# A change to a kernel

A Trainium2 kernel in raw Bass. Each change is traced through the code before it is run; then its result is given, and at the end why.

## The inputs

From the reference program:

~~~python
kernel_name = 'mk_gnn_preln_d2_gnn_r8_da5cb5'
_drawn_inputs = setup_inputs
def setup_inputs(seed: int=0):
    np.random.seed(seed)
    _w = jnp.asarray
    def _rec_inputs():
        import jax
        import jax.numpy as jnp
        _gk = jax.random.key(seed)
        x = -0.0001006 + 1 * jax.random.normal(jax.random.fold_in(_gk, 1), (6250, 96), jnp.float32)
        src = jax.random.randint(jax.random.fold_in(_gk, 2), (100000,), 0, 6250, jnp.int32)
        dst = jnp.minimum((6250 * jax.random.uniform(jax.random.fold_in(_gk, 3), (100000,)) ** 2.0).astype(jnp.int32), 49999)
        _o = jnp.argsort(dst, stable=True)
        src = src[_o]
        dst = dst[_o]
        return (x, src, dst)
    x, src, dst = _rec_inputs()
    def _L0_gnn_setup():
        import jax, jax.numpy as jnp
        import numpy as np
        N_NODES = 6250
        N_EDGES = 100000
        IN_FEATS = 96
        OUT_FEATS = 96
        EPS = 1e-08
        key = jax.random.key(seed)
        k1, k2, k3, k4, k5 = jax.random.split(key, 5)
        feat = jax.random.normal(k1, (N_NODES, IN_FEATS), dtype=jnp.float32)
        src = jax.random.randint(k2, (N_EDGES,), 0, N_NODES, dtype=jnp.int32)
        dst = jax.random.randint(k3, (N_EDGES,), 0, N_NODES, dtype=jnp.int32)
        edge_index = jnp.stack([src, dst], axis=0)
        gain = float(np.sqrt(2.0))
        bound = gain * float(np.sqrt(6.0 / (IN_FEATS + OUT_FEATS)))
        W_self = jax.random.uniform(k4, (OUT_FEATS, IN_FEATS), minval=-bound, maxval=bound, dtype=jnp.float32)
        W_neigh = jax.random.uniform(k5, (OUT_FEATS, IN_FEATS), minval=-bound, maxval=bound, dtype=jnp.float32)
        return {'feat': feat, 'edge_index': edge_index, 'W_self': W_self, 'W_neigh': W_neigh}
    _L0_gnn_all = _L0_gnn_setup()
    _L0_gnn_in = {k: v for k, v in _L0_gnn_all.items() if k in ('W_self', 'W_neigh')}
    del _L0_gnn_all
    def _L1_gnn_setup():
        import jax, jax.numpy as jnp
        import numpy as np
        N_NODES = 6250
        N_EDGES = 100000
        D_MODEL = 96
        HEADS = 4
        key = jax.random.key(seed)
        ks = jax.random.split(key, 6)
        scale = 1.0 / np.sqrt(D_MODEL)
        return {'embeds': jax.random.normal(ks[0], (N_NODES, D_MODEL), dtype=jnp.float32), 'qW': jax.random.normal(ks[1], (D_MODEL, D_MODEL), dtype=jnp.float32) * scale, 'kW': jax.random.normal(ks[2], (D_MODEL, D_MODEL), dtype=jnp.float32) * scale, 'vW': jax.random.normal(ks[3], (D_MODEL, D_MODEL), dtype=jnp.float32) * scale, 'rows': jax.random.randint(ks[4], (N_EDGES,), 0, N_NODES, dtype=jnp.int32), 'cols': jax.random.randint(ks[5], (N_EDGES,), 0, N_NODES, dtype=jnp.int32)}
    _L1_gnn_all = _L1_gnn_setup()
    _L1_gnn_in = {k: v for k, v in _L1_gnn_all.items() if k in ('qW', 'kW', 'vW')}
    del _L1_gnn_all
    return {'x': x, 'src': src, 'dst': dst, 'L0_gnn_W_self': _L0_gnn_in['W_self'], 'L0_gnn_W_neigh': _L0_gnn_in['W_neigh'], 'L1_gnn_qW': _L1_gnn_in['qW'], 'L1_gnn_kW': _L1_gnn_in['kW'], 'L1_gnn_vW': _L1_gnn_in['vW']}
def setup_inputs(seed=0):
    import zlib
    import numpy as np
    out = dict(_drawn_inputs(seed))
    spreads = {}
    factors = {}
    for name, (base, spread) in spreads.items():
        noise = np.random.default_rng([zlib.crc32(name.encode()), seed]).standard_normal(out[name].shape)
        drawn = base * np.exp(spread * noise) if base else spread * noise
        out[name] = jnp.asarray(drawn.astype(out[name].dtype))
    for name, factor in factors.items():
        out[name] = (out[name] * factor).astype(out[name].dtype)
    return out
~~~

## The kernel

This version passes the check below. Parts that the changes do not touch are left out, as marked.

~~~python
import concourse.bass as bass
from concourse import mybir
from contextlib import ExitStack
P = 128
N_NODES = 6250
N_EDGES = 100000
D = 96
HEADS = 4
DH = D // HEADS
EPS_LN = 1e-5
EPS = 1e-8
NB = -(-N_NODES // P)
NPAD = NB * P
TAIL = N_NODES - (NB - 1) * P
BLK = -(-(-(-N_EDGES // P)) // P)
GT = 4
# ... lines 17 to 37 stand in the diff
MID, LOW = D + 1, 2 * D + 1
W1 = D + HEADS
NT7 = 7
STEPS7 = NB // NT7
LOADS = ((0, 2), (2, 5), (5, STEPS7))
HALF = 512
assert NB <= NEXT and GT * 6 <= 24 and NB % NT7 == 0 and max(TILES0, TILES1) <= 2 * HALF
class Bucketing:
    def __init__(self, name, sem, key, other, unit_shift, units, lists, unit_bucket):
        self.key, self.other = key, other
        self.unit_shift, self.units, self.tiles = unit_shift, units, (units << unit_shift) // P
        self.other_idx, self.local = lists
        self.unit_bucket = unit_bucket
        self.step = sem(f"s_{name}_step")
        self.counts = sem(f"s_{name}_counts")
        self.totals = sem(f"s_{name}_totals")
# ... lines 54 to 59 stand in the diff
        self.hot_rows = sem(f"s_{name}_hot_rows")
        self.hot_tiles = sem(f"s_{name}_hot_tiles")
        self.code_rows = sem(f"s_{name}_code_rows")
        self.scattered = sem(f"s_{name}_scattered")
        self.code = sem(f"s_{name}_code")
        self.lists = sem(f"s_{name}_lists")
def gnn_program(nc, x, src, dst, w_self, w_neigh, qw, kw, vw, h_table, kv_table, out):
    f32, i32, f16, bf16 = mybir.dt.float32, mybir.dt.int32, mybir.dt.float16, mybir.dt.bfloat16
# ... lines 68 to 70 left out
    with ExitStack() as ctx:
        def sb(name, shape, dt):
            return ctx.enter_context(nc.sbuf_tensor(name, shape, dt))
        def sem(name):
            return ctx.enter_context(nc.semaphore(name))
        iota_h = sb("iota_h", [P, TILES0], f16)
        iota_f = sb("iota_f", [P, P], f32)
# ... lines 78 to 80 left out
        ident = sb("ident", [P, P], f32)
        before = sb("before", [P, P], f32)
        ones = sb("ones", [P, P], f32)
        ones_h = sb("ones_h", [P, 1], f16)
        zeros_h = sb("zeros_h", [P, P], f16)
        eps_col = sb("eps_col", [P, 1], f32)
        w_rows = sb("w_rows", [D, 2, D], f32)
        w_in = sb("w_in", [D, 2, D], f32)
# ... lines 89 to 96 stand in the diff
        units_f = sb("units_f", [P, NB], f32)
        units_end = sb("units_end", [P, NB], f32)
# ... lines 99 to 107 stand in the diff
        local1 = sb("local1", [P, TILES1 + AHEAD], f32)
        window = sb("window", [1, 2, 2 * P], i32)
        bucket1 = sb("bucket1", [1, TILES1], i32)
# ... lines 111 to 115 left out
        parts = sb("parts", [P, NB, SPLIT], bf16)
        stat = sb("stat", [P, NB], f32)
        stat2 = sb("stat2", [P, NB], f32)
        acc = sb("acc", [P, NB + 1, W1], f32)
# ... lines 120 to 129 left out
        flat = lambda t: t.rearrange("p a f -> p (a f)")
# ... lines 131 to 133 left out
        iota_i = flat3(msg[:, :, :, :])[:, 2 * BLK * P:2 * BLK * P + TILES0].bitcast(i32)
        msg0 = flat3(msg[:, :, :, :])[:, 0:RING * GT * SPLIT // 2].bitcast(bf16).rearrange("p (r g f) -> p r g f", r=RING, g=GT)
        hot0 = flat3(hot[:, :, :, :]).bitcast(bf16).rearrange("p (r g e) -> p r g e", r=RING, g=GT)
        mean_t = flat3(hot[:, :, :, :])[0:D, 0:2 * NT7 * P].rearrange("p (k t e) -> p k t e", k=2, t=NT7)
        kv_stage = flat3(msg[:, :, :, :])[:, 0:4 * NT7 * D].rearrange("p (k t f) -> p k t f", k=2, t=NT7)
        CPAD = COLS + 2 * CC
# ... lines 140 to 145 stand in the diff
        psB = ctx.enter_context(nc.psum_tensor("psB", [P, 2 * HALF], f32))
        psC = ctx.enter_context(nc.psum_tensor("psC", [P, 2 * HALF], f32))
        psD = ctx.enter_context(nc.psum_tensor("psD", [P, 2 * HALF], f32))
        BK0 = Bucketing("bk0", sem, edge_dst, edge_src, 9, GROUPS0, (idx0, local0), window[:, 0, :])
        BK1 = Bucketing("bk1", sem, edge_src, edge_dst, 7, TILES1, (idx1, local1), bucket1[:, :])
# ... lines 151 to 153 left out
        s_x_in = [sem(f"s_x_in{i}") for i in range(len(LOADS))]
        s_w_in = sem("s_w_in")
        s_iota = sem("s_iota")
        s_const = sem("s_const")
        s_dve = sem("s_dve")
# ... lines 159 to 161 left out
        s_w_t = sem("s_w_t")
        s_w_ready = sem("s_w_ready")
# ... lines 164 to 173 left out
        s_parts = sem("s_parts")
        s_h_table = sem("s_h_table")
# ... lines 176 to 190 left out
        s_node_t = sem("s_node_t")
        s_node_t_in = sem("s_node_t_in")
# ... lines 193 to 198 stand in the diff
        s_residual = sem("s_residual")
        s_kv_table = [sem(f"s_kv_table{i}") for i in range(2)]
# ... lines 201 to 213 left out
        def wait(eng, semaphore, value):
            if not isinstance(value, int) or value > 0:
                eng.wait_ge(semaphore, value)
        def rounds(eng, count, step):
            for n in range(RING):
                step(n, n)
            with eng.Fori(1, count // RING) as i:
# ... lines 221 to 232 left out
        bank = lambda ps, k: ps[:, k * HALF:(k + 1) * HALF]
        halves = lambda n: ((0, HALF), (HALF, n)) if n > HALF else ((0, n),)
        tiles_of_step = lambda i: slice(i * NT7, (i + 1) * NT7)
        PER = HALF // D
        A, B, C = A_GROUPS, A_GROUPS + B_GROUPS, RAW_GROUPS
        @block.sync
        def _(sp):
# ... lines 240 to 261 left out
            sp.dma_start(w_rows[:, 0, :], w_self).then_inc(s_w_in, 16)
            sp.dma_start(w_rows[:, 1, :], w_neigh).then_inc(s_w_in, 16)
            for k, w in enumerate((qw, kw, vw)):
                sp.dma_start(w_qkv[:, k * D:(k + 1) * D], w).then_inc(s_w_in, 16)
# ... lines 266 to 268 left out
            for a, b in LOADS:
                sp.wait_ge(s_parts, b)
                sp.dma_start(by_tile(h_table[a * NT7 * P:b * NT7 * P, :]), parts[:, a * NT7:b * NT7, :]).then_inc(s_h_table, 16)
            for i in range(STEPS7):
                sp.wait_ge(s_kv_low, i + 1)
                sp.wait_ge(s_kv_high, i + 1)
# ... lines 275 to 283 left out
            sp.wait_ge(s_h_table, 16 * len(LOADS))
# ... lines 285 to 288 left out
        def _(pool):
            nc.gpsimd.iota(iota_part_i[:, :], [[0, 1]], base=0, channel_multiplier=1).then_inc(s_iota, 1)
            nc.gpsimd.iota(iota_i, [[1, TILES0]], base=0, channel_multiplier=0).then_inc(s_iota, 1)
            goal = pool.alloc_register("staged_goal")
            def gather(staged, gathered, lo, hi, table, rows):
                with pool.Fori(lo // RING, hi // RING):
                    for u in range(RING):
                        pool.wait_ge(staged, goal)
                        pool.reg_add(goal, goal, 1)
                        for g in range(GT):
                            nc.gpsimd.indirect_dma_start(
                                rows[:, u, g, :], None, table,
                                bass.IndirectOffsetOnAxis(ap=idx_stage[:, u, g:g + 1], axis=0)).then_inc(gathered[u], 16)
            def low_part(k, i, low):
                t = tiles_of_step(i)
                pool.wait_ge(s_mid, k * STEPS7 + i + 1)
                nc.gpsimd.tensor_tensor(parts[:, t, low:low + D], work[:, t, :], parts[:, t, low - D:low], ALU.subtract).then_inc(s_parts, 1)
            for i in range(STEPS7):
                low_part(0, i, LOW)
            pool.wait_ge(s_h_table, 16 * len(LOADS))
# ... lines 309 to 313 left out
            for i in range(STEPS7):
                t = tiles_of_step(i)
                pool.wait_ge(s_h, STEPS7 + i + 1)
                nc.gpsimd.tensor_tensor(xs[:, t, :], xs[:, t, :], h[:, t, :], ALU.add).then_inc(s_residual, 1)
# ... lines 318 to 325 left out
        def _(act):
# ... lines 327 to 330 left out
            def deviation(k):
                act.wait_ge(s_var, (k + 1) * STEPS7)
                nc.scalar.activation(stat[:, :], stat2[:, :], ACT.Sqrt, bias=eps_col[:, :], scale=1.0 / D).then_inc(s_sd, 1)
            def mid_part(k, i, mid):
                act.wait_ge(s_rest, k * STEPS7 + i + 1)
                copy(parts[:, tiles_of_step(i), mid:mid + D], work[:, tiles_of_step(i), :]).then_inc(s_mid, 1)
            def stage_cols(b, m, slot):
                copy(cols_stage[:, slot, :, :], cols[:, bass.ds(m * CC, CC), :]).then_inc(b.cols_staged, 1)
            def code_chunk(b, m, slot):
# ... lines 340 to 342 left out
                for c in range(CC):
                    for part in range(2):
                        last = nc.scalar.mul(code_row[:, slot % 2, c, part, :], hot_row[:, slot % 2, c, :],
                                             cols_stage[:, slot, c, 2 + part:3 + part])
# ... lines 347 to 351 left out
            def code_steps(b, m, slot):
                code_chunk(b, m, slot)
                copy(cols_stage[:, (slot + 2) % 4, :, :], cols[:, bass.ds(m * CC + 2 * CC, CC), :]).then_inc(b.cols_staged, 1)
            def stage_lists(idx, local, n, u, staged):
                copy(loc_stage[:, u, :], local[:, bass.ds(n * GT, GT)])
                copy(idx_stage[:, u, :], idx[:, bass.ds(n * GT, GT)]).then_inc(staged, 1)
# ... lines 358 to 364 left out
            for i in range(STEPS7):
                act.wait_ge(s_h, i + 1)
                copy(parts[:, tiles_of_step(i), 0:D], h[:, tiles_of_step(i), :]).then_inc(s_high, 1)
# ... lines 368 to 373 stand in the diff
                with act.Fori(0, CHUNKS // 4) as i:
                    for c in range(4):
                        code_steps(BK0, i * 4 + c, c)
                act.wait_ge(BK0.lists, 1)
# ... lines 378 to 380 left out
            with act.Fori(0, B // RING) as i:
                for u in range(RING):
                    restage0(i * RING + u, u)
            start_codes(BK1)
            with act.Fori(B // RING, C // RING) as i:
                for u in range(RING):
                    n = i * RING + u
                    for c in range(C_CHUNKS):
                        code_steps(BK1, (n - B) * C_CHUNKS + c, (C_CHUNKS * u + c) % 4)
                    restage0(n, u)
            with act.If_ne(r, 0):
                with act.Fori(C // RING, GROUPS0 // RING) as i:
# ... lines 393 to 395 left out
            for i in range(STEPS7 + 2):
                if i < STEPS7:
                    act.wait_ge(s_node_t, i + 1)
                    wait(act, s_dense, i - 1)
                    copy(node_t[:, i % 2, :, :], transposed(psA))
# ... lines 401 to 404 left out
            def h1_t_out(i):
                act.wait_ge(s_node_t, STEPS7 + i + 1)
                wait(act, s_kv_made, i - 1)
                copy(node_t[:, i % 2, :, :], transposed(psA)).then_inc(s_node_t_in, 1)
            h1_t_out(0)
            for i in range(STEPS7):
                if i + 1 < STEPS7:
                    h1_t_out(i + 1)
                act.wait_ge(s_q_made, i + 1)
# ... lines 414 to 420 stand in the diff
                    last = copy(kv_stage[:, i % 2, 2 * k:2 * k + 2, :], bank(psC, k)[:, 0:4 * D].rearrange("p (t f) -> p t f", f=2 * D))
                last.then_inc(s_kv_low, 1)
                mid_part(1, i, D)
            act.wait_ge(BK1.lists, 1)
            for n in range(RING):
                stage_lists(idx1, local1, n, n, s_staged1)
            def hot_t_out(n, u):
                act.wait_ge(s_hot_t, n + 1)
                wait(act, s_q_edge, n - 1)
                copy(hot_t[:, u % 2, :, :], bank(psA, u % 2).rearrange("p (g e) -> p g e", g=GT)).then_inc(s_hot_t_in, 1)
            def attend_step(n, u):
                act.wait_ge(s_clipped, n + 1)
                wait(act, s_summed1, n - 1)
# ... lines 434 to 442 left out
        def _(dve):
            V = nc.vector
            chain = [0]
            def link(ins, semaphore=s_dve, count=chain):
                count[0] = count[0] + 1
                ins.then_inc(semaphore, 1)
                dve.wait_ge(semaphore, count[0])
            V.memset(raw[:, :, BLK - 1, :], -1).then_inc(s_raw_set, 1)
            V.memset(xs[:, NB - 1, :], 0.0).then_inc(s_x_set, 1)
            V.memset(ones[:, :], 1.0)
# ... lines 453 to 455 left out
            V.memset(parts[:, :, D:MID], 1.0)
            V.memset(parts[:, :, SPLIT - 1:SPLIT], 0.0)
# ... lines 458 to 465 left out
            link(V.tensor_copy(iota_f[:, :], iota_i[:, 0:P]))
            V.tensor_copy(iota_b[:, :], iota_i[:, 0:2 * P])
            V.tensor_copy(iota_h[:, :], iota_i[:, :])
            V.tensor_scalar(before[:, :], iota_f[:, :], iota_part[:, :], None, ALU.is_gt)
            V.tensor_scalar(ident[:, :], iota_f[:, :], iota_part[:, :], None, ALU.is_equal).then_inc(s_const, 1)
            over = lambda ap: ap.unsqueeze(2).to_broadcast([P, NT7, D])
            def row_sum(k, i):
                V.tensor_reduce(stat[:, tiles_of_step(i)], xs[:, tiles_of_step(i), :], X, ALU.add).then_inc(s_row_sum, 1)
            def centre(k, i):
                t = tiles_of_step(i)
                dve.wait_ge(s_row_sum, k * STEPS7 + i + 1)
                V.scalar_tensor_tensor(work[:, t, :], over(stat[:, t]), -1.0 / D, xs[:, t, :], ALU.mult, ALU.add).then_inc(s_centred, 1)
            def variance(k, i):
                t = tiles_of_step(i)
                dve.wait_ge(s_squared, k * STEPS7 + i + 1)
                V.tensor_reduce(stat2[:, t], h[:, t, :], X, ALU.add).then_inc(s_var, 1)
            def inverse_deviation(k):
                dve.wait_ge(s_sd, k + 1)
                V.reciprocal(stat2[:, :], stat[:, :]).then_inc(s_rstd, 1)
                dve.wait_ge(s_rstd, k + 1)
            def normalise(i):
                t = tiles_of_step(i)
                V.scalar_tensor_tensor(h[:, t, :], work[:, t, :], 0.0, over(stat2[:, t]), ALU.max, ALU.mult).then_inc(s_h, 1)
# ... lines 489 to 492 left out
            tile_ends = base[:, 0:2 * BLK].rearrange("p (k b) -> p k b", k=2)
            filled = scan[:, 0:BLK * P].rearrange("p (b e) -> p b e", b=BLK)
            V.tensor_reduce(tile_ends[:, 0, :], dsts, X, ALU.max)
            link(V.tensor_scalar(filled, dsts, 0.0, float(2 * NPAD), ALU.is_lt, ALU.mult))
            link(V.tensor_tensor(filled, filled, dsts, ALU.add))
            V.tensor_reduce(tile_ends[:, 1, :], filled, X, ALU.min).then_inc(s_tile_ends, 1)
# ... lines 499 to 506 stand in the diff
            gi_max, gi_min = ints[0:BLK, G:2 * G], ints[0:BLK, 0:G]
            V.tensor_reduce(g_max, psD[0:BLK, 0:P].rearrange("p (g t) -> p g t", t=GT), X, ALU.max)
            link(V.tensor_reduce(g_min, psD[0:BLK, P:2 * P].rearrange("p (g t) -> p g t", t=GT), X, ALU.min))
            V.tensor_copy(gi_max, g_max)
            link(V.tensor_copy(gi_min, g_min))
            V.tensor_scalar(gi_max, gi_max, 7, None, ALU.arith_shift_right)
            link(V.tensor_scalar(gi_min, gi_min, 7, None, ALU.arith_shift_right))
            link(V.tensor_scalar(gi_min, gi_min, NB - 1.0, None, ALU.min))
            link(V.tensor_tensor(g_max, gi_max, gi_min, ALU.subtract))
            V.tensor_scalar(gi_max, g_max, 0.0, None, ALU.is_gt).then_inc(s_windows, 1)
            link(V.tensor_reduce(g_min[:, 0:1], g_max, X, ALU.max))
            V.tensor_scalar(g_span, g_min[:, 0:1], 1.0, None, ALU.is_gt).then_inc(s_windows, 1)
            dve.wait_ge(s_window_all, 1)
            V.tensor_scalar(slow[:, :], psD[0:1, HALF:HALF + 1], 1.0, None, ALU.mult).then_inc(s_wide, 1)
            dve.wait_ge(s_window_row, 32)
            V.tensor_copy(scan[0:1, 0:BLK * G], window[0:1, 0, 0:BLK * G]).then_inc(s_window_f, 1)
            V.scalar_tensor_tensor(window[0:1, 0, 0:BLK * G], window[0:1, 1, 0:BLK * G], float(NEXT), window[0:1, 0, 0:BLK * G], ALU.mult, ALU.add)
            V.tensor_scalar(idx0[:, 0:RAWT], edge_src[:, 0:RAWT], 0.0, None, ALU.max)
            dve.wait_ge(s_window_all, 2)
            V.scalar_tensor_tensor(
                local0[:, 0:RAWT].rearrange("p (g t) -> p g t", t=GT),
                psD[:, 0:RAW_GROUPS].unsqueeze(2).to_broadcast([P, RAW_GROUPS, GT]), -float(P),
                edge_dst[:, 0:RAWT].rearrange("p (g t) -> p g t", t=GT), ALU.mult, ALU.add).then_inc(s_lists0, 1)
            for i in range(STEPS7 + 3):
                for c, (a, b) in enumerate(LOADS):
                    if i == a:
                        dve.wait_ge(s_x_in[c], 32 if b == STEPS7 else 16)
                if i < STEPS7:
                    row_sum(0, i)
                if 1 <= i <= STEPS7:
# ... lines 537 to 542 stand in the diff
                if i + 1 < STEPS7:
                    normalise(i + 1)
                t = tiles_of_step(i)
                dve.wait_ge(s_high, i + 1)
                V.tensor_tensor(work[:, t, :], h[:, t, :], parts[:, t, 0:D], ALU.subtract).then_inc(s_rest, 1)
            def codes(b, do):
                keys, others = b.key[:, 0:COLS], b.other[:, 0:COLS]
                w, wi = scan[:, 0:COLS], ints[:, 0:COLS]
                do(V.tensor_copy(wi, keys))
                do(V.tensor_scalar(wi, wi, 7, None, ALU.arith_shift_right))
                do(V.tensor_copy(bucket[:, :], wi))
                do(V.tensor_copy(wi, others))
                do(V.tensor_scalar(wi, wi, 10, None, ALU.arith_shift_right))
                do(V.tensor_copy(position[:, :], wi))
                do(V.scalar_tensor_tensor(w, position[:, :], -1024.0, others, ALU.mult, ALU.add))
                do(V.tensor_scalar(cols[:, 0:COLS, 3], w, 1.0 / 1024.0, None, ALU.mult))
                do(V.scalar_tensor_tensor(w, bucket[:, :], -float(P), keys, ALU.mult, ALU.add))
# ... lines 560 to 568 stand in the diff
                do(V.tensor_scalar(units_i[:, :], psD[:, NB:2 * NB], float((1 << b.unit_shift) - 1), None, ALU.add))
                do(V.tensor_scalar(units_i[:, :], units_i[:, :], b.unit_shift, None, ALU.arith_shift_right))
                do(V.tensor_copy(units_f[:, :], units_i[:, :]))
                V.tensor_tensor_scan(units_end[:, :], ones[:, 0:NB], units_f[:, :], 0.0, ALU.mult, ALU.add).then_inc(b.units_end, 1)
                dve.wait_ge(b.units_end, 1)
                do(V.tensor_tensor(base[:, :], units_end[:, :], units_f[:, :], ALU.subtract))
                do(V.scalar_tensor_tensor(base[:, :], base[:, :], float(1 << b.unit_shift), psD[:, 0:NB], ALU.mult, ALU.add))
                dve.wait_ge(b.end_t, 1)
                do(V.tensor_copy(end_col[0:NB, :], psD[0:NB, HALF:HALF + 1]))
                V.tensor_scalar(past_end[0:NB, 0:b.units], iota_h[0:NB, 0:b.units], end_col[0:NB, :], None, ALU.is_ge).then_inc(b.past_end, 1)
# ... lines 579 to 590 stand in the diff
                do(V.tensor_copy(wi, position[:, :]))
                do(V.tensor_scalar(wi, wi, 7, None, ALU.arith_shift_right))
                do(V.tensor_copy(cols[:, 0:COLS, 1], wi))
                V.scalar_tensor_tensor(cols[:, 0:COLS, 0], cols[:, 0:COLS, 1], -float(P), position[:, :], ALU.mult, ALU.add)
                V.memset(cols[:, COLS:CPAD, :], 0.0).then_inc(b.cols, 1)
            def hot_chunk(b, m, slot):
                dve.wait_ge(b.cols_staged, m + 1)
                dve.wait_ge(b.scattered, m + 1)
                for c in range(CC):
                    last = V.tensor_scalar(hot_row[:, slot % 2, c, :], iota_h[:, 0:P], cols_stage[:, slot, c, 0:1], None, ALU.is_equal)
                last.then_inc(b.hot_rows, 1)
                for c in range(CC):
                    last = V.tensor_scalar(hot_tile[:, slot % 2, c, 0:b.tiles], iota_h[:, 0:b.tiles], cols_stage[:, slot, c, 1:2], None, ALU.is_equal)
                last.then_inc(b.hot_tiles, 1)
            def decode(b, do):
                code = scan[:, 0:b.tiles].bitcast(i32)
                wi = ints[:, 0:b.tiles]
                dve.wait_ge(b.code, 1)
                dve.wait_ge(b.cols_staged, CHUNKS + 2)
                do(V.tensor_scalar(code, psA[:, 0:b.tiles], 1024.0, None, ALU.mult))
                do(V.tensor_scalar(wi, code, 13, None, ALU.arith_shift_right))
                V.tensor_scalar(b.other_idx[:, 0:b.tiles], code, 8191, None, ALU.bitwise_and)
# ... lines 613 to 619 stand in the diff
                codes(BK0, do)
# ... lines 621 to 636 stand in the diff
                        hot_chunk(BK0, i * 4 + c, c)
                decode(BK0, do)
                dve.wait_ge(BK0.lists, 1)
# ... lines 640 to 642 left out
            def make_hot0(n, u):
                dve.wait_ge(s_staged0, n + 1)
                for g in range(GT):
                    ins = V.tensor_scalar(hot0[:, u % RING, g, :], iota_b[:, :], loc_stage[:, u % RING, g:g + 1], None, ALU.is_equal)
                    if g == 0:
                        ins.then_inc(s_added0, 1)
                ins.then_inc(s_hot0, 1)
            def load_window(n):
                dve.reg_load(window_reg, window[0:1, 0, bass.ds(n, 1)])
            def add0(n, u):
                dve.reg_alu(first_bucket, window_reg, NEXT - 1, ALU.bitwise_and)
                dve.reg_alu(two_buckets, window_reg, NEXT, ALU.bitwise_and)
                w = dve.snap(first_bucket, min_val=0, max_val=NB - 1)
                dve.wait_ge(s_summed0, n + 1)
                dve.wait_ge(s_added0, n + 3)
                sums = flat(acc[:, bass.ds(w, 1), 0:W0])
                V.tensor_tensor(sums, sums, bank(psB, u % 2)[:, 0:W0], ALU.add)
# ... lines 660 to 688 stand in the diff
            packed = packed1[:, 0:GROUPS1]
# ... lines 690 to 711 stand in the diff
            def add_x1(i):
                dve.wait_ge(s_dense, i + 1)
                for k, (a, b) in enumerate(((0, PER), (PER, NT7))):
                    xt = xs[:, i * NT7 + a:i * NT7 + b, :]
                    last = V.tensor_tensor(xt, xt, bank((psC, psD)[i % 2], k)[:, 0:(b - a) * D].rearrange("p (t f) -> p t f", f=D), ALU.add)
# ... lines 717 to 731 left out
            for i in range(STEPS7):
# ... lines 733 to 735 left out
                for k, (a, b) in enumerate(((0, PER), (PER, NT7))):
                    t = slice(i * NT7 + a, i * NT7 + b)
                    last = V.tensor_tensor(work[:, t, :], bank(psB, k)[:, 0:(b - a) * D].rearrange("p (t f) -> p t f", f=D), parts[:, t, 0:D], ALU.subtract)
                last.then_inc(s_rest, 1)
                dve.wait_ge(s_kv_made, i + 1)
                if i >= 2:
                    dve.wait_ge(s_kv_table[i % 2], 16 * (i // 2))
                for k in range(2):
                    a, b = 2 * k + 4, min(2 * k + 6, NT7)
                    last = V.tensor_copy(kv_stage[:, i % 2, a:b, :], bank(psD, k)[:, 0:(b - a) * 2 * D].rearrange("p (t f) -> p t f", f=2 * D))
                last.then_inc(s_kv_high, 1)
            link(V.memset(acc[:, :, :], 0.0))
            tile_regs = [dve.alloc_register(f"tile_bucket{g}") for g in range(GT)]
            def hot1_tile(n, u, g):
                if g == 0:
                    dve.wait_ge(s_staged1, n + 1)
                ins = V.tensor_scalar(hot[:, u % RING, g, :], iota_f[:, :], loc_stage[:, u % RING, g:g + 1], None, ALU.is_equal)
                if g == GT - 1:
                    ins.then_inc(s_hot1, 1)
            def add1_tile(n, u, g):
                b = dve.snap(tile_regs[g], min_val=0, max_val=NB - 1)
                sums = flat(acc[:, bass.ds(b, 1), :])
                if g == 0:
                    dve.wait_ge(s_summed1, n + 1)
                wait(dve, s_added1, n * GT + g)
                V.tensor_tensor(sums, sums, bank(psC, u % 2)[:, g * W1:(g + 1) * W1], ALU.add).then_inc(s_added1, 1)
# ... lines 762 to 766 left out
            def attend_step(n, u):
# ... lines 768 to 770 left out
                link(V.tensor_tensor(prod[:, :, :], bank(psB, u % 2)[:, 0:GT * D].rearrange("p (g f) -> p g f", g=GT),
                                     msg[:, u, :, 0:D], ALU.mult))
                link(V.tensor_reduce(score[:, u % 2, :], prod[:, :, :].rearrange("p g (h d) -> p (g h) d", d=DH), X, ALU.add))
# ... lines 774 to 779 left out
                wait(dve, s_summed1, n - 1)
                V.tensor_tensor(weighted[:, u % 2, :, 0:D].rearrange("p g (h d) -> p g h d", h=HEADS),
                                msg[:, u, :, D:2 * D].rearrange("p g (h d) -> p g h d", h=HEADS),
                                weighted[:, u % 2, :, D:W1].unsqueeze(3).to_broadcast([P, GT, HEADS, DH]),
                                ALU.mult).then_inc(s_weighted, 1)
# ... lines 785 to 787 left out
            dve.wait_ge(s_kv_high, STEPS7)
# ... lines 789 to 793 left out
            start = chain[0]
            for n in range(RING):
                attend_step(n, n)
            with dve.Fori(1, GROUPS1 // RING) as i:
                chain[0] = i * (LINKS1 * RING) + start
                for u in range(RING):
                    attend_step(i * RING + u, u)
            chain[0] = start + LINKS1 * GROUPS1
# ... lines 802 to 804 left out
            link(V.tensor_scalar(rec[:, :, :], acc[:, 0:NB, D:W1], EPS, None, ALU.add))
            link(V.reciprocal(rec[:, :, :], rec[:, :, :]))
            dve.wait_ge(s_residual, STEPS7)
            by_head = lambda t: t.rearrange("p t (h d) -> p t h d", h=HEADS)
            def scale_sums(i):
                t = tiles_of_step(i)
                link(V.tensor_tensor(by_head(work[:, t, :]), by_head(acc[:, t, 0:D]),
                                     rec[:, t, :].unsqueeze(3).to_broadcast([P, NT7, HEADS, DH]), ALU.mult))
            for i in range(STEPS7):
                scale_sums(i)
                t = tiles_of_step(i)
                V.tensor_tensor(work[:, t, :], work[:, t, :], xs[:, t, :], ALU.add).then_inc(s_out_ready, 1)
        @block.tensor
        def _(pe):
# ... lines 819 to 828 stand in the diff
                    last = T(ps[:, b * P:(b + 1) * P], raw_f[:, k, b, :], ident[:, :])
                last.then_inc(s_edge_t, 1)
            pe.wait_ge(s_tile_ends, 1)
# ... lines 832 to 842 stand in the diff
                mm(psD[:, NB:2 * NB], ones[:, :], counts[:, :], start=True, stop=True).then_inc(b.totals, 1)
                pe.wait_ge(b.units_end, 1)
                mm(psD[0:NB, HALF:HALF + 1], units_end[0:1, :], ones[0:1, 0:1], start=True, stop=True).then_inc(b.end_t, 1)
                pe.wait_ge(b.past_end, 1)
                for lo, hi in halves(b.units):
                    last = mm(psC[0:1, lo:hi], ones_h[0:NB, :], past_end[0:NB, lo:hi], start=True, stop=True)
                last.then_inc(b.unit_bucket_sum, 1)
            def start_scatter(b):
                for lo, hi in halves(b.tiles):
                    mm(psA[:, lo:hi], zeros_h[:, :], iota_h[:, lo:hi], start=True, stop=False).then_inc(b.scattered, 1)
            def scatter_chunk(b, m, slot):
                pe.wait_ge(b.hot_tiles, m + 1)
                pe.wait_ge(b.code_rows, m + 1)
                for c in range(CC):
                    for part in range(2):
                        for lo, hi in halves(b.tiles):
                            last = mm(psA[:, lo:hi], code_row[:, slot % 2, c, part, :], hot_tile[:, slot % 2, c, lo:hi],
                                      start=False, stop=False)
                last.then_inc(b.scattered, 1)
            def end_scatter(b):
                for lo, hi in halves(b.tiles):
                    last = mm(psA[:, lo:hi], zeros_h[:, :], iota_h[:, lo:hi], start=False, stop=True)
# ... lines 865 to 870 stand in the diff
                    for c in range(4):
                        scatter_chunk(BK0, i * 4 + c, c)
                end_scatter(BK0)
                pe.wait_ge(BK0.lists, 1)
            pe.wait_ge(s_lists0, 1)
            two_buckets = pe.alloc_register("pe_two_buckets")
            def sum0_half(n, u, half):
                o = bank(psB, u % 2)[:, half * P:half * P + W0]
                for g in range(GT):
                    for k, (lo, hi) in enumerate(((0, W0), (MID, MID + D), (LOW, LOW + D))):
                        last = mm(o[:, 0:hi - lo], hot0[:, u, g, half * P:(half + 1) * P], msg0[:, u, g, lo:hi],
                                  start=(g == 0 and k == 0), stop=(g == GT - 1 and k == 2))
                return last
            def sum_group0(n, u):
                pe.reg_load(two_buckets, window[0:1, 1, bass.ds(n, 1)])
# ... lines 886 to 891 left out
            with pe.Fori(0, A // RING) as i:
                for u in range(RING):
                    sum_group0(i * RING + u, u)
            bucket_totals(BK1)
# ... lines 896 to 901 stand in the diff
                    n = i * RING + u
                    sum_group0(n, u)
                    for c in range(C_CHUNKS):
                        scatter_chunk(BK1, (n - B) * C_CHUNKS + c, (C_CHUNKS * u + c) % 4)
            end_scatter(BK1)
            with pe.If_ne(r, 0):
                with pe.Fori(C // RING, GROUPS0 // RING) as i:
                    for u in range(RING):
                        sum_group0(i * RING + u, u)
            pe.wait_ge(BK1.lists, 1)
            def transpose_h_mean(i):
                pe.wait_ge(s_mean, i + 1)
                wait(pe, s_node_t_in, i)
                for source, ps in ((h, psA), (work, psB)):
                    for t in range(NT7):
                        last = T(ps[0:D, t * P:(t + 1) * P], source[:, i * NT7 + t, :], ident[:, :])
                last.then_inc(s_node_t, 1)
            transpose_h_mean(0)
            for i in range(STEPS7):
# ... lines 921 to 923 left out
                wait(pe, s_x1, i - 1)
                for t in range(NT7):
                    o = bank((psC, psD)[i % 2], t // PER)[:, (t % PER) * D:(t % PER + 1) * D]
                    mm(o, node_t[:, i % 2, t, :], w_in[:, 0, :], start=True, stop=False)
                    last = mm(o, mean_t[:, i % 2, t, :], w_in[:, 1, :], start=False, stop=True)
                last.then_inc(s_dense, 1)
            def transpose_h1(i):
                pe.wait_ge(s_h, STEPS7 + i + 1)
                pe.wait_ge(s_node_t_in, STEPS7 + i)
                for t in range(NT7):
                    last = T(psA[0:D, t * P:(t + 1) * P], h[:, i * NT7 + t, :], ident[:, :])
                last.then_inc(s_node_t, 1)
            transpose_h1(0)
            for i in range(STEPS7):
# ... lines 938 to 940 left out
                pe.wait_ge(s_rest, STEPS7 + i)
                for t in range(NT7):
# ... lines 943 to 950 stand in the diff
            q_packed = pe.alloc_register("q_packed")
            q_regs = [pe.alloc_register(f"q_bucket{g}") for g in range(GT)]
            def load_q_buckets(n):
                pe.reg_load(q_packed, packed1[0:1, bass.ds(n, 1)])
                unpack(pe, q_regs, q_packed)
            def transpose_hot(n, u):
                pe.wait_ge(s_hot1, n + 1)
                wait(pe, s_hot_t_in, n - 1)
                for g in range(GT):
                    last = T(bank(psA, u % 2)[:, g * P:(g + 1) * P], hot[:, u % RING, g, :], ident[:, :])
                last.then_inc(s_hot_t, 1)
            def q_of_edges(n, u):
                pe.wait_ge(s_hot_t_in, n + 1)
                wait(pe, s_clipped, n - 1)
                for g in range(GT):
                    b = pe.snap(q_regs[g], min_val=0, max_val=NB - 1)
                    for k in range(3):
                        last = mm(bank(psB, u % 2)[:, g * D:(g + 1) * D], hot_t[:, u % 2, g, :],
                                  flat(parts[:, bass.ds(b, 1), k * D:(k + 1) * D]), start=(k == 0), stop=(k == 2))
                last.then_inc(s_q_edge, 1)
            def sum_weighted(n, u):
                pe.wait_ge(s_weighted, n + 1)
                wait(pe, s_added1, (n - 1) * GT)
# ... lines 974 to 978 left out
            pe.wait_ge(s_parts, 2 * STEPS7)
# ... lines 980 to 1005 left out
~~~

## The check

Each version is built for the chip and then run in the instruction-level simulator with its race detector on. The run must end, and the outputs must be finite and agree with the reference within bounds. A version can fail by a data race, a semaphore race, a deadlock, NaN or inf, wrong values, a read of memory that it has not written, or a refusal by the build. The simulator fills memory that was never written with NaN and refuses most reads of bytes that still belong to an earlier tile. The race detector takes semaphore waits and drains, with what follows from them, as order. Queue order serves between TensorE's matmuls and transposes, except in the row-tile case below; on another engine it does not order a compute instruction's write after an earlier compute instruction's read, whatever the distance. It also counts as data races, when nothing orders them, two engines on one PSUM bank and 32-partition quadrant, reads included; two matmuls from different row tiles of one tiling mode into one bank and quadrant; and two Pool instructions in which different Q7 cores both read or both write the same 16 partitions, the cores being counted from each operand's start partition. A wait on an engine's compute instruction covers its earlier compute instructions. Most reads of SBUF or PSUM bytes last written under another tensor's name are refused, padding included.

## Change 1, to the kernel above

~~~diff
--- before.py
+++ after.py
@@ -17,21 +17,22 @@
 RAWT = -(-(-(-N_EDGES // P)) // GT) * GT
 RAW_GROUPS = RAWT // GT
 RING = 4
-CC = 3
+CC = 5
 GROUPS0 = -(-((N_EDGES + NB * (GT * P - 1)) // (GT * P)) // RING) * RING
 TILES0 = GROUPS0 * GT
 TILES1 = -(-((N_EDGES + NB * (P - 1)) // P) // (GT * RING)) * GT * RING
 GROUPS1 = TILES1 // GT
 AHEAD = RING * GT
 NEXT = 64
-A_COUNTS = 3
+A_COUNTS = 4
 A_GROUPS = (NB - 1) // A_COUNTS
-B_GROUPS = NB - 1
+B_PLACED = 2
+B_GROUPS = (NB - 1) // B_PLACED
 C_GROUPS = RAW_GROUPS - A_GROUPS - B_GROUPS
 C_CHUNKS = -(-(-(-RAWT // CC)) // C_GROUPS)
 CHUNKS = C_CHUNKS * C_GROUPS
 COLS = CHUNKS * CC
-assert CHUNKS % 4 == 0 and C_CHUNKS == 2 and A_GROUPS * A_COUNTS == NB - 1
+assert CHUNKS % 4 == 0 and A_GROUPS * A_COUNTS == B_GROUPS * B_PLACED == NB - 1 and NB % 2 == 1 and A_COUNTS < CC
 assert A_GROUPS % RING == B_GROUPS % RING == C_GROUPS % RING == 0 and COLS <= BLK * P
 W0 = D + 1
 SPLIT = 3 * D + 2
@@ -54,6 +55,7 @@
         self.units_end = sem(f"s_{name}_units_end")
         self.end_t = sem(f"s_{name}_end_t")
         self.past_end = sem(f"s_{name}_past_end")
+        self.place = sem(f"s_{name}_place")
         self.unit_bucket_sum = sem(f"s_{name}_unit_bucket_sum")
         self.cols = sem(f"s_{name}_cols")
         self.cols_staged = sem(f"s_{name}_cols_staged")
@@ -89,8 +91,9 @@
         w_qkv = sb("w_qkv", [D, 3 * D], f32)
         edge_src = sb("edge_src", [P, BLK * P], f32)
         edge_dst = sb("edge_dst", [P, BLK * P], f32)
-        mask = sb("mask", [P, COLS], f16)
+        mask = sb("mask", [P, 2, COLS], f16)
         scan = sb("scan", [P, TILES0], f32)
+        places = sb("places", [P, 2, COLS], f32)
         position = sb("position", [P, COLS], f32)
         counts = sb("counts", [P, NB], f32)
         units_i = sb("units_i", [P, NB], i32)
@@ -99,9 +102,6 @@
         base = sb("base", [P, NB], f32)
         end_col = sb("end_col", [P, 1], f32)
         cols_stage = sb("cols_stage", [P, 4, CC, 4], f32)
-        hot_tile = sb("hot_tile", [P, 2, CC, TILES0], f16)
-        hot_row = sb("hot_row", [P, 2, CC, P], f16)
-        code_row = sb("code_row", [P, 2, CC, 2, P], f16)
         idx0 = sb("idx0", [P, TILES0 + AHEAD], i32)
         local0 = sb("local0", [P, TILES0 + AHEAD], f32)
         idx1 = sb("idx1", [P, TILES1 + AHEAD], i32)
@@ -140,6 +140,12 @@
         cols = flat(work[:, :, :])[:, 0:4 * CPAD].rearrange("p (t c) -> p t c", c=4)
         ints = flat(work[:, :, :])[:, 4 * CPAD:4 * CPAD + TILES0].bitcast(i32)
         bucket = flat(work[:, :, :])[:, 4 * CPAD + TILES0:4 * CPAD + TILES0 + COLS // 2].bitcast(f16)
+        parts_h = flat(parts[:, :, :]).bitcast(f16)
+        TILE_END, CODE_END, ROW_END = 2 * CC * TILES0, 2 * CC * (TILES0 + 2 * P), 2 * CC * (TILES0 + 3 * P)
+        assert ROW_END <= NB * SPLIT
+        hot_tile = parts_h[:, 0:TILE_END].rearrange("p (s c t) -> p s c t", s=2, c=CC)
+        code_row = parts_h[:, TILE_END:CODE_END].rearrange("p (s c k e) -> p s c k e", s=2, c=CC, k=2)
+        hot_row = parts_h[:, CODE_END:ROW_END].rearrange("p (s c e) -> p s c e", s=2, c=CC)
         past_end = hot_tile[:, 0, 0, :]
         g_span = units_f[0:BLK, 0:1]
         psA = ctx.enter_context(nc.psum_tensor("psA", [P, 2 * HALF], f32))
@@ -193,6 +199,7 @@
         s_dense = sem("s_dense")
         s_x1 = sem("s_x1")
         s_q_made = sem("s_q_made")
+        s_kv_made_low = sem("s_kv_made_low")
         s_kv_made = sem("s_kv_made")
         s_kv_low = sem("s_kv_low")
         s_kv_high = sem("s_kv_high")
@@ -368,6 +375,7 @@
                 if i:
                     mid_part(0, i - 1, MID)
             mid_part(0, STEPS7 - 1, MID)
+            act.wait_ge(s_h_table, 16 * len(LOADS))
             r = is_slow(act, "act_slow")
             with act.If_ne(r, 0):
                 start_codes(BK0)
@@ -414,7 +422,7 @@
                 for k, (a, b) in enumerate(((0, PER), (PER, NT7))):
                     last = copy(parts[:, i * NT7 + a:i * NT7 + b, 0:D], bank(psB, k)[:, 0:(b - a) * D].rearrange("p (t f) -> p t f", f=D))
                 last.then_inc(s_high, 1)
-                act.wait_ge(s_kv_made, i + 1)
+                act.wait_ge(s_kv_made_low, i + 1)
                 if i >= 2:
                     act.wait_ge(s_kv_table[i % 2], 16 * (i // 2))
                 for k in range(2):
@@ -499,8 +507,6 @@
             for k, (e, ps) in enumerate(((edge_src, psB), (edge_dst, psC))):
                 dve.wait_ge(s_edge_t, k + 1)
                 V.tensor_copy(e[:, :], ps[:, 0:BLK * P]).then_inc(s_edge, 1)
-            dve.wait_ge(s_w_t, 1)
-            V.tensor_copy(w_in[:, :, :], psD[0:D, HALF:HALF + 2 * D].rearrange("p (w f) -> p w f", w=2)).then_inc(s_w_ready, 1)
             dve.wait_ge(s_tile_ends_t, 1)
             G = P // GT
             g_max, g_min = position[0:BLK, 0:G], position[0:BLK, G:2 * G]
@@ -537,6 +543,8 @@
                     centre(0, i - 1)
                 if i >= 3:
                     variance(0, i - 3)
+            dve.wait_ge(s_w_t, 1)
+            V.tensor_copy(w_in[:, :, :], psA[0:D, 0:2 * D].rearrange("p (w f) -> p w f", w=2)).then_inc(s_w_ready, 1)
             inverse_deviation(0)
             normalise(0)
             for i in range(STEPS7):
@@ -560,9 +568,9 @@
                 do(V.tensor_scalar(w, w, 1.0, 8.0, ALU.add, ALU.mult))
                 do(V.tensor_tensor(cols[:, 0:COLS, 2], w, position[:, :], ALU.add))
                 do(V.memset(position[:, :], 0.0))
-            def count_bucket(b, k, do):
-                do(V.tensor_scalar(mask[:, :], bucket[:, :], iota_f[:, bass.ds(k, 1)], None, ALU.is_equal, ALU.add,
-                                   accum_out=counts[:, bass.ds(k, 1)]))
+            def count_bucket(b, k, to):
+                return V.tensor_scalar(to, bucket[:, :], iota_f[:, bass.ds(k, 1)], None, ALU.is_equal, ALU.add,
+                                       accum_out=counts[:, bass.ds(k, 1)])
             def bucket_starts(b, do):
                 V.tensor_copy(units_f[:, :], counts[:, :]).then_inc(b.counts, 1)
                 dve.wait_ge(b.totals, 1)
@@ -579,12 +587,30 @@
             def unit_buckets(b, do):
                 dve.wait_ge(b.unit_bucket_sum, 1)
                 do(V.tensor_scalar(b.unit_bucket[:, 0:b.units], psC[0:1, 0:b.units], NB - 1.0, None, ALU.min))
-            def place_bucket(b, k, do):
-                w = scan[:, 0:COLS]
-                do(V.tensor_scalar(mask[:, :], bucket[:, :], iota_f[:, bass.ds(k, 1)], None, ALU.is_equal))
-                do(V.tensor_tensor_scan(w, ones[:, 0:1].to_broadcast([P, COLS]), mask[:, :], base[:, bass.ds(k, 1)], ALU.mult, ALU.add))
-                do(V.tensor_tensor(w, w, mask[:, :], ALU.mult))
-                do(V.tensor_tensor(position[:, :], position[:, :], w, ALU.add))
+            def mask_bucket(b, k, slot):
+                V.tensor_scalar(mask[:, slot % 2, :], bucket[:, :], iota_f[:, bass.ds(k, 1)], None, ALU.is_equal).then_inc(b.place, 1)
+            def scan_bucket(b, k, slot):
+                dve.wait_ge(b.place, k * 4 - 1 if not isinstance(k, int) or k else 1)
+                V.tensor_tensor_scan(places[:, slot % 2, :], ones[:, 0:1].to_broadcast([P, COLS]), mask[:, slot % 2, :],
+                                     base[:, bass.ds(k, 1)], ALU.mult, ALU.add).then_inc(b.place, 1)
+            def add_places(b, k, slot):
+                dve.wait_ge(b.place, k * 4 + 4)
+                return V.tensor_tensor(position[:, :], position[:, :], places[:, slot % 2, :], ALU.add)
+            def select_places(b, k, slot):
+                dve.wait_ge(b.place, k * 4 + 1 if not isinstance(k, int) or k else 2)
+                V.tensor_tensor(places[:, slot % 2, :], places[:, slot % 2, :], mask[:, slot % 2, :], ALU.mult).then_inc(b.place, 1)
+            def place_first(b):
+                mask_bucket(b, 0, 0)
+                scan_bucket(b, 0, 0)
+                mask_bucket(b, 1, 1)
+                select_places(b, 0, 0)
+            def place_bucket(b, k, slot, beside=None):
+                scan_bucket(b, k, slot)
+                if beside:
+                    beside()
+                add_places(b, k - 1, slot + 1).then_inc(b.place, 1)
+                mask_bucket(b, k + 1, slot + 1)
+                select_places(b, k, slot)
             def rows_and_tiles(b, do):
                 wi = ints[:, 0:COLS]
                 do(V.tensor_scalar(position[:, :], position[:, :], -1.0, None, ALU.add))
@@ -613,7 +639,7 @@
                 V.tensor_scalar(b.local[:, 0:b.tiles], wi, -1.0, None, ALU.add).then_inc(b.lists, 1)
             r = is_slow(dve, "dve_slow")
             dve.wait_ge(s_lists0, 1)
-            dve.wait_ge(s_parts, STEPS7)
+            dve.wait_ge(s_h_table, 16 * len(LOADS))
             with dve.If_ne(r, 0):
                 chain0 = [0]
                 do = lambda ins: link(ins, BK0.step, chain0)
@@ -621,16 +647,16 @@
                 start = chain0[0]
                 with dve.Fori(0, NB) as k:
                     chain0[0] = k * 1 + start
-                    count_bucket(BK0, k, do)
+                    do(count_bucket(BK0, k, hot_tile[:, 0, 0, 0:COLS]))
                 chain0[0] = start + NB
                 bucket_starts(BK0, do)
                 unit_buckets(BK0, do)
                 do(V.memset(window[:, 1, :], 0))
-                start = chain0[0]
-                with dve.Fori(0, NB) as k:
-                    chain0[0] = k * 4 + start
-                    place_bucket(BK0, k, do)
-                chain0[0] = start + 4 * NB
+                place_first(BK0)
+                with dve.Fori(0, NB // 2) as i:
+                    for c in range(2):
+                        place_bucket(BK0, i * 2 + (1 + c), 1 + c)
+                do(add_places(BK0, NB - 1, NB - 1))
                 rows_and_tiles(BK0, do)
                 with dve.Fori(0, CHUNKS // 4) as i:
                     for c in range(4):
@@ -660,29 +686,25 @@
                 with dve.If_ne(two_buckets, 0):
                     sums = flat(acc[:, bass.ds(w + 1, 1), 0:W0])
                     V.tensor_tensor(sums, sums, bank(psB, u % 2)[:, P:P + W0], ALU.add)
-            def group_steps(lo, hi, beside, links):
-                start = chain[0]
+            def group_steps(lo, hi, beside):
                 with dve.Fori(lo // RING, hi // RING) as i:
-                    if links:
-                        chain[0] = i * (RING * links) + (start - lo * links)
                     for u in range(RING):
                         n = i * RING + u
                         add0(n, u)
                         make_hot0(n + 1, u + 1)
                         load_window(n + 1)
                         beside(n, u)
-                chain[0] = start + (hi - lo) * links
             half = NB // 2
             V.memset(acc[:, 0:half, :], 0.0).then_inc(s_added0, 1)
             V.memset(acc[:, half:, :], 0.0).then_inc(s_added0, 1)
             make_hot0(0, 0)
             load_window(0)
             codes(BK1, link)
-            count_bucket(BK1, 0, link)
             def counts_beside(n, u):
                 for c in range(A_COUNTS):
-                    count_bucket(BK1, n * A_COUNTS + (1 + c), link)
-            group_steps(0, A, counts_beside, A_COUNTS)
+                    count_bucket(BK1, n * A_COUNTS + (1 + c), hot_tile[:, u % 2, c, 0:COLS])
+            group_steps(0, A, counts_beside)
+            link(count_bucket(BK1, 0, hot_tile[:, 0, A_COUNTS, 0:COLS]))
             bucket_starts(BK1, link)
             unit_buckets(BK1, link)
             tiles_of = bucket1[:, :].rearrange("o (g t) -> o g t", t=GT)
@@ -690,22 +712,32 @@
             link(V.scalar_tensor_tensor(packed, tiles_of[:, :, 3], float(NEXT), tiles_of[:, :, 2], ALU.mult, ALU.add))
             link(V.scalar_tensor_tensor(packed, packed, float(NEXT), tiles_of[:, :, 1], ALU.mult, ALU.add))
             link(V.scalar_tensor_tensor(packed, packed, float(NEXT), tiles_of[:, :, 0], ALU.mult, ALU.add))
-            place_bucket(BK1, 0, link)
-            group_steps(A, B, lambda n, u: place_bucket(BK1, n - (A - 1), link), 4)
+            place_first(BK1)
+            with dve.Fori(A // RING, B // RING) as i:
+                for u in range(RING):
+                    n = i * RING + u
+                    def group_beside():
+                        add0(n, u)
+                        make_hot0(n + 1, u + 1)
+                        load_window(n + 1)
+                    for c in range(B_PLACED):
+                        place_bucket(BK1, n * B_PLACED + (1 + c - B_PLACED * A), 1 + c, None if c else group_beside)
+            link(add_places(BK1, NB - 1, NB - 1))
             rows_and_tiles(BK1, link)
             def chunks_beside(n, u):
                 for c in range(C_CHUNKS):
                     hot_chunk(BK1, (n - B) * C_CHUNKS + (C_CHUNKS + c), (C_CHUNKS * (u + 1) + c) % 4)
             for c in range(C_CHUNKS):
                 hot_chunk(BK1, c, c)
-            group_steps(B, C, chunks_beside, 0)
+            group_steps(B, C, chunks_beside)
             with dve.If_ne(r, 0):
-                group_steps(C, GROUPS0, lambda n, u: None, 0)
+                group_steps(C, GROUPS0, lambda n, u: None)
+            deg = acc[:, 0:NB, D:W0].rearrange("p t o -> p (t o)")
+            link(V.memset(stat[:, :], 0.0))
+            link(V.tensor_scalar(stat[:, :], deg, EPS, None, ALU.add))
+            link(V.reciprocal(stat2[:, :], stat[:, :]))
             decode(BK1, link)
             dve.wait_ge(BK1.lists, 1)
-            deg = acc[:, 0:NB, D:W0].rearrange("p t o -> p (t o)")
-            link(V.tensor_scalar(stat[:, :], deg, EPS, None, ALU.add))
-            link(V.reciprocal(stat2[:, :], stat[:, :]))
             def mean(i):
                 t = tiles_of_step(i)
                 V.scalar_tensor_tensor(work[:, t, :], acc[:, t, 0:D], EPS, over(stat2[:, t]), ALU.add, ALU.mult).then_inc(s_mean, 1)
@@ -819,10 +851,6 @@
             mm = nc.tensor.matmul
             T = nc.tensor.transpose
             pe.wait_ge(s_const, 1)
-            pe.wait_ge(s_w_in, 80)
-            for k in range(2):
-                last = T(psD[0:D, HALF + k * D:HALF + (k + 1) * D], w_rows[:, k, :], ident[0:D, 0:D])
-            last.then_inc(s_w_t, 1)
             pe.wait_ge(s_raw_f, 1)
             for k, ps in ((0, psB), (1, psC)):
                 for b in range(BLK):
@@ -832,11 +860,14 @@
             for k in range(2):
                 last = T(psD[0:BLK, k * P:(k + 1) * P], base[:, k * BLK:(k + 1) * BLK], ident[:, :])
             last.then_inc(s_tile_ends_t, 1)
-            pe.wait_ge(s_w_ready, 1)
             pe.wait_ge(s_windows, 2)
             mm(psD[0:1, HALF:HALF + 1], ones[0:BLK, 0:1], g_span, start=True, stop=True).then_inc(s_window_all, 1)
             pe.wait_ge(s_window_f, 1)
             mm(psD[:, 0:BLK * P // GT], ones[0:1, :], scan[0:1, 0:BLK * P // GT], start=True, stop=True).then_inc(s_window_all, 1)
+            pe.wait_ge(s_w_in, 80)
+            for k in range(2):
+                last = T(psA[0:D, k * D:(k + 1) * D], w_rows[:, k, :], ident[0:D, 0:D])
+            last.then_inc(s_w_t, 1)
             def bucket_totals(b):
                 pe.wait_ge(b.counts, 1)
                 mm(psD[:, 0:NB], before[:, :], counts[:, :], start=True, stop=True)
@@ -865,6 +896,7 @@
                 last.then_inc(b.code, 1)
             r = is_slow(pe, "pe_slow")
             with pe.If_ne(r, 0):
+                pe.wait_ge(s_w_ready, 1)
                 bucket_totals(BK0)
                 start_scatter(BK0)
                 with pe.Fori(0, CHUNKS // 4) as i:
@@ -896,6 +928,7 @@
             with pe.Fori(A // RING, B // RING) as i:
                 for u in range(RING):
                     sum_group0(i * RING + u, u)
+            pe.wait_ge(s_w_ready, 1)
             start_scatter(BK1)
             with pe.Fori(B // RING, C // RING) as i:
                 for u in range(RING):
@@ -943,8 +976,10 @@
                     last = mm(bank(psB, t // PER)[:, (t % PER) * D:(t % PER + 1) * D], node_t[:, i % 2, t, :], w_qkv[:, 0:D], start=True, stop=True)
                 last.then_inc(s_q_made, 1)
                 wait(pe, s_kv_low, i)
-                wait(pe, s_kv_high, i)
                 for t in range(NT7):
+                    if t == 4:
+                        last.then_inc(s_kv_made_low, 1)
+                        wait(pe, s_kv_high, i)
                     last = mm(bank(psC if t < 4 else psD, t // 2 % 2)[:, (t % 2) * 2 * D:(t % 2 + 1) * 2 * D], node_t[:, i % 2, t, :],
                               w_qkv[:, D:3 * D], start=True, stop=True)
                 last.then_inc(s_kv_made, 1)
~~~

### Trace

1. The diff, hunk by hunk.
- Constants: CC 3 to 5, A_COUNTS 3 to 4, new B_PLACED = 2, other asserts.
- New semaphore `place` per Bucketing.
- `mask` gets two slots; new `places`; separate `hot_tile`, `hot_row`, `code_row` go and become f16 views of `parts`.
- New `s_kv_made_low`; ACT waits on `s_h_table`, and on `s_kv_made_low` before reading psC.
- The `w_in` copy moves from psD bank 1, early, to psA bank 0, after the x loop.
- `count_bucket` takes its output and loses the link; `place_bucket` becomes a pipeline of mask, scan, select, add.
- DVE waits on `s_h_table` instead of `s_parts`.
- `group_steps` loses `links`; the B phase has its own loop; the degree reciprocal moves before `decode`, behind a memset of `stat`.
- PE: weight transposes move to psA, `s_w_ready` is waited before `bucket_totals(BK0)` and `start_scatter(BK1)`, and the kv matmuls are split at t == 4.

2. Constants. NB = 49, BLK = 7, RAWT = 784, RAW_GROUPS = 196, GROUPS0 = 248, TILES0 = 992, TILES1 = 832. A_GROUPS = 12, B_GROUPS = 24, C_GROUPS = 160, so A = 12, B = 36, C = 196. C_CHUNKS = ceil(157/160) = 1, CHUNKS = 160, COLS = 800. The asserts hold: 12*4 = 24*2 = 48, 49 is odd, 4 < 5, the three group counts divide by 4, and 800 <= 896.

3. Space in views. ROW_END = 10*(992+384) = 13760, against 49*290 = 14210. In `work`: CPAD = 810, and 3240+992+400 = 4632 of 4704. In SBUF, 16512 bytes leave; `places` adds 6400, `mask` 1616, `cols_stage` 128 and `position` 32. The total falls.

4. Do the new views overwrite live data in `parts`? The last layer 0 reader is the `h_table` DMA. SP waits `s_parts` 2, 5, 7 and each DMA adds 16; DVE and ACT both wait for 48, the full total. Pool's `low_part` writes precede `s_parts` 7, and ACT's `mid_part` precedes Pool through `s_mid`. Can that wait deadlock ACT? Its last `mid_part(0, STEPS7 - 1, MID)` is issued before it, so SP can finish. Closed.

5. Does layer 1 find ones or masks left in `parts`? It reads `k * D:(k + 1) * D` for k 0..2. ACT rewrites 0:D, `mid_part(1, i, D)` rewrites 96:192, and Pool's `low_part` the rest, gated by `pe.wait_ge(s_parts, 2 * STEPS7)`. Those writes follow `s_q_made`, which follows decode, hence `b.code` and the last scatter read. The ones at D:MID serve only layer 0's table. Closed.

6. Counting without links. `count_bucket(BK1, n * 4 + (1 + c), hot_tile[:, u % 2, c, 0:COLS])` covers k = 1..4 at n = 0 and 45..48 at n = 11; k = 0 follows with a link into c = 4. Outputs are 800 of 992 wide. Do two unordered writes meet in a slot? Counts of n = 2 reuse the slot of n = 0. `add0(2)` waits `s_added0` 5: two memsets plus the first tiles of hot0 0, 1, 2. The first tile of hot0 2 is issued in n = 1, after counts of n = 0, so the wait covers them. The pattern repeats through n = 11. The final link completes every count before `units_f` reads them. `past_end` then reuses slot 0, c 0, after links; PE's read is confirmed by `unit_bucket_sum`.

7. The placing pipeline, by value of `place`. place_first: mask 0 gives 1; scan 0 waits 1, gives 2; mask 1 gives 3; select 0 waits 2, gives 4. For k = 1: scan waits 3, gives 5; add 0 waits 4, gives 6; mask 2 gives 7; select 1 waits 5, gives 8. For k = 2: scan waits 7, gives 9; add 1 waits 8, gives 10; mask 3 gives 11; select 2 waits 9, gives 12. In general scan k waits for mask k at 4k-1, select k for scan k at 4k+1, and add k-1 for select k-1 at 4k.

8. Write after read in that pipeline. Mask k+1 overwrites the slot read by scan and select k-1; the wait for 4k just before covers both. Scan k overwrites the `places` slot read by add k-2, increment 4k-2; its wait is 4k-1. Add k-1 updates `position` after add k-2, also covered. Last trip, n = 35, c = 1: k = 70+2-24 = 48, slot 2, even like k. Mask 49 reads `iota_f[:, 49]`, inside 128 columns, and matches nothing. Final add waits 196 = 4+48*4, on slot 0. All increments are DVE's own, issued in order, and the Trainium skill gives VectorE a strict FIFO queue. No semaphore race.

9. `group_beside` within B: `add0(n)` waits `s_added0` n+3, whose last increment is issued after `add0(n-1)`, so the accumulation into `acc` stays ordered. `n`, `u` are used at once, so late binding does no harm. `load_window(n + 1)` still precedes the next `add0`.

10. C phase, one chunk per group. `start_scatter` gives `scattered` 2. `hot_chunk` m waits m+1, so chunk m-2 has been read: correct for two slots. PE's chunk n-B needs the hot chunk made one group earlier. The extra chunk at n = 195 is m = 160: it waits `cols_staged` 161 of 162 and `scattered` 161, that is chunk 158. Staging reaches column 159*5+10+5 = 810 = CPAD. Slots: B divides by 4, so slot u matches m % 4. Lines 340 to 342 of ACT are left out and unchanged.

11. Weights through psA. PE writes psA after `s_w_in` 80; DVE reads after `s_w_t`. The next printed PE write to psA is `start_scatter`, behind `s_w_ready` on either path. Dense matmuls read `w_in` later on the same path. Does dropping the early wait expose psD bank 1? Nothing occupies it now before `mm(psD[0:1, HALF:HALF + 1]`. DVE's copy needs only x loads, window results and the transposes, all issued by PE before it can block on `s_w_ready`. No cycle.

12. The kv split. At t == 4, `last` is the t = 3 matmul, so `s_kv_made_low` covers both psC banks; ACT reads only psC. PE rewrites psC behind `s_kv_low` i and psD behind `s_kv_high` i. `node_t` reuse still waits on `s_kv_made`, which covers all seven tiles.

13. Degree hoist. Is the last `add0` complete before `deg` is read? `link(V.memset(stat[:, :], 0.0))` comes after it and its wait covers it. The reciprocal has its own link. `decode` does not touch `stat2`, and `mean` reads it afterwards.

14. Weighing. No fault was found in order, counts, bounds or space. The riskiest new access is DVE and ACT writing scratch into `parts`; `wait_ge(s_h_table, 16 * len(LOADS))` closes it at entry, and the chain decode to `s_q_made` at exit. Next are the unlinked counts, closed by `dve.wait_ge(s_added0, n + 3)`. The remaining risk lies in left-out lines and in index expressions on DVE registers. The forecast is a pass.

Verdict before the run: it passes the check (chance of passing: 88 in 100).

### Result

The version passed the check.

## Why change 1 passed

A near version failed with a data race:

~~~text
RaceCondition: Single-core race (core 0)
READ(acc) without proper synchronization with prior op WRITE(acc) which is DVE instruction #2987, but this READ is only synchronized with DVE instructions through #2976.
Prior Instruction I-2420 : DVE TensorTensor out=[dt.float32@acc_set:R[DVE_tmp_2425][[5000, 128], [1, 97]]] in=[dt.float32@acc_set:R[DVE_tmp_2425][[5000, 128], [1, 97]], dt.float32@psB_set+512:[[1024, 128], [1, 97]]] op=AluOpType.add 
[cut]
~~~

From that version to this one:

~~~diff
--- before.py
+++ after.py
@@ -734,4 +734,5 @@
                 group_steps(C, GROUPS0, lambda n, u: None)
             deg = acc[:, 0:NB, D:W0].rearrange("p t o -> p (t o)")
+            link(V.memset(stat[:, :], 0.0))
             link(V.tensor_scalar(stat[:, :], deg, EPS, None, ALU.add))
             link(V.reciprocal(stat2[:, :], stat[:, :]))
~~~

The likeliest place to break was the degree computation, now hoisted above `decode(BK1, link)`. In the kernel before the change, the links and waits of `decode`, ending in `dve.wait_ge(BK1.lists, 1)`, stood between the last group sums and the read of `deg`.

The last `add0` writes `acc` with a `V.tensor_tensor` that increments nothing, and `deg` is column `D` of the same `acc`. In the C phase `chunks_beside` adds no wait on DVE's own semaphores. The `s_added0` wait inside a later `add0` covers only earlier groups, so nothing covers the last one.

`link(V.memset(stat[:, :], 0.0))` closes this. It comes after the last `add0`, increments `s_dve` and waits for it, and by the stated check rule a wait on a compute instruction covers the engine's earlier compute instructions. Its zeros are overwritten at once, so only the wait matters.

The near version lacks exactly that line. Its message names a DVE add into `acc` from `psB_set+512`, 97 wide, which matches the first sum of `add0` for odd `u`, and a read of `acc` synchronized only through #2976 while the write is #2987. The reader is cut from the message; from the differing line it is likely `link(V.tensor_scalar(stat[:, :], deg, EPS, None, ALU.add))`.

On a chip. No chip run of this version is shown, and a pass in the simulator leaves that open.

The trace in hindsight. The forecast was right. Step 13 decided it: it asked whether the last `add0` is complete before `deg` is read and closed that on the memset's link, the line whose absence the near run punishes. Step 14 ranked the scratch views in `parts` and the unlinked counts as the riskiest accesses and did not repeat this one.

Step 2 is false on two values. `GROUPS0` floors 125039 // 512 to 244 and rounds that up to a multiple of 4, which leaves 244, not 248, so TILES0 is 976, not 992. The error carries into step 3, where ROW_END is 13600 of 14210, `work` is filled to 4616 of 4704 and 16320 bytes leave SBUF, and into step 6, where the outputs are 800 of 976 wide. Every bound still holds and the total still falls. Step 11 says that DVE's `w_in` copy needs only the x loads, window results and transposes; it leaves out the `s_squared` waits in `variance`, which also stand before the copy.

Recounted and confirmed: 160 chunks and COLS 800, final `place` value 196, and 162 stagings with the last column at 810.

The pass settles for the simulator, on the paths that these inputs take, the view reuse in `parts`, the four-increment placing pipeline, and the doubt about left-out lines in steps 10 and 14. Step 11 rests on printed PE writes only.

To carry over. When a block is moved above code whose links and waits used to stand before it, check that its first read of a buffer still follows a wait covering the last same-engine write that has no increment. A linked instruction that looks idle may be that wait.
